# A change to a kernel

A Trainium2 kernel in raw Bass. Each change is traced through the code before it is run; then its result is given, and at the end why.

## The inputs

From the reference program:

~~~python
kernel_name = 'mk_seq_postln_d1_jaxref_r4_5e6651'
_drawn_inputs = setup_inputs
def setup_inputs(seed: int=0):
    np.random.seed(seed)
    _w = jnp.asarray
    def _L0_attn_setup():
        import math
        import jax, jax.numpy as jnp
        import numpy as np
        B, S, DIM, HEADS = (1, 512, 256, 16)
        HEAD_DIM = DIM // HEADS
        key = jax.random.key(seed)
        ks = jax.random.split(key, 6)
        scale = DIM ** (-0.5)
        x = jax.random.normal(ks[0], (B, S, DIM), jnp.float32)
        wq = jax.random.normal(ks[1], (DIM, DIM), jnp.float32) * scale
        wk = jax.random.normal(ks[2], (DIM, DIM), jnp.float32) * scale
        wv = jax.random.normal(ks[3], (DIM, DIM), jnp.float32) * scale
        wo = jax.random.normal(ks[4], (DIM, DIM), jnp.float32) * scale
        pope_bias = -jax.random.uniform(ks[5], (HEADS, HEAD_DIM), jnp.float32) * 3.0
        return {'x': x, 'wq': wq, 'wk': wk, 'wv': wv, 'wo': wo, 'pope_bias': pope_bias}
    _L0_attn_in = _L0_attn_setup()
    def _L0_ffn_setup():
        import math
        import jax, jax.numpy as jnp
        import numpy as np
        D_MODEL = 256
        D_HIDDEN = 1024
        N_EXPERTS = 8
        TOP_K = 2
        CAPACITY_FACTOR = 1.25
        key = jax.random.key(seed)
        ks = jax.random.split(key, 8)
        s = 0.02
        x = jax.random.normal(ks[0], (4, 512, D_MODEL), dtype=jnp.float32)
        router_w = jax.random.normal(ks[1], (D_MODEL, N_EXPERTS), dtype=jnp.float32) * s
        router_b = jnp.zeros((N_EXPERTS,), dtype=jnp.float32)
        w1 = jax.random.normal(ks[2], (N_EXPERTS, D_MODEL, D_HIDDEN), dtype=jnp.float32) * s
        b1 = jnp.zeros((N_EXPERTS, D_HIDDEN), dtype=jnp.float32)
        w2 = jax.random.normal(ks[3], (N_EXPERTS, D_HIDDEN, D_MODEL), dtype=jnp.float32) * s
        b2 = jnp.zeros((N_EXPERTS, D_MODEL), dtype=jnp.float32)
        return {'x': x, 'router_w': router_w, 'router_b': router_b, 'w1': w1, 'b1': b1, 'w2': w2, 'b2': b2}
    _L0_ffn_in = _L0_ffn_setup()
    _d = {'L0_attn_x': _L0_attn_in['x'], 'L0_attn_wq': _L0_attn_in['wq'], 'L0_attn_wk': _L0_attn_in['wk'], 'L0_attn_wv': _L0_attn_in['wv'], 'L0_attn_wo': _L0_attn_in['wo'], 'L0_attn_pope_bias': _L0_attn_in['pope_bias'], 'L0_ffn_router_w': _L0_ffn_in['router_w'], 'L0_ffn_router_b': _L0_ffn_in['router_b'], 'L0_ffn_w1': _L0_ffn_in['w1'], 'L0_ffn_b1': _L0_ffn_in['b1'], 'L0_ffn_w2': _L0_ffn_in['w2'], 'L0_ffn_b2': _L0_ffn_in['b2']}
    _x0 = _d['L0_attn_x']
    _d['L0_attn_x'] = jax.random.normal(jax.random.fold_in(jax.random.key(seed), 1), (4, 1024, 256), dtype=_x0.dtype)
    del _x0
    return _d
def setup_inputs(seed=0):
    import zlib
    import numpy as np
    out = dict(_drawn_inputs(seed))
    spreads = {'L0_ffn_router_b': (0.0, 0.473), 'L0_ffn_b1': (0.0, 0.8), 'L0_ffn_b2': (0.0, 0.4)}
    factors = {}
    for name, (base, spread) in spreads.items():
        noise = np.random.default_rng([zlib.crc32(name.encode()), seed]).standard_normal(out[name].shape)
        drawn = base * np.exp(spread * noise) if base else spread * noise
        out[name] = jnp.asarray(drawn.astype(out[name].dtype))
    for name, factor in factors.items():
        out[name] = (out[name] * factor).astype(out[name].dtype)
    return out
~~~

## The kernel

This version passes the check below. Parts that the changes do not touch are left out, as marked.

~~~python
from contextlib import ExitStack
import concourse.bass as bass
from concourse import mybir
F32 = mybir.dt.float32
F32R = mybir.dt.float32r
BF16 = mybir.dt.bfloat16
I32 = mybir.dt.int32
ALU = mybir.AluOpType
ACT = mybir.ActivationFunctionType
AX = mybir.AxisListType
P = 128
BATCH, SEQ, DIM, HEADS = 4, 1024, 256, 16
HD = DIM // HEADS
EXPERTS, HIDDEN = 8, 1024
TOKENS = BATCH * SEQ
CAP = -(-TOKENS * 5 // (EXPERTS * 4))
SLOTS = EXPERTS * CAP
EPS = 1e-5
PI = 3.1415927410125732
KC = DIM // P
TB = SEQ // P
GH = 4
GROUPS = HEADS // GH
HALF = SEQ // 2
# ... lines 25 to 30 left out
ST = CAP // P
HK = HIDDEN // P
# ... lines 33 to 35 left out
WIDE = TOKEN + 1
# ... lines 37 to 61 left out
    for u, (b, t0, t1) in enumerate(UNITS):
# ... lines 63 to 75 left out
UNITS = [(b, 0, TB) for b in range(BATCH - 1)] + [(BATCH - 1, 0, TB // 2), (BATCH - 1, TB // 2, TB)]
# ... lines 77 to 82 left out
def build(nc, x_d, xT_d, wq_d, wk_d, wv_d, wo_d, bias_d, wr_d, br_d, w1_d, b1_d, w2_d, b2_d,
# ... lines 84 to 87 left out
    number, n = {}, 0
# ... lines 89 to 92 left out
    split_d = nc.dram_tensor("split_scratch", (2, BATCH, 2, HEADS, 2 * HD, SEQ), F32).ap()
    disp_d = nc.dram_tensor("dispatched", (SLOTS, WIDE), F32).ap()
    sum_d = nc.dram_tensor("sum_scratch", (TOKENS + CAP, DIM), F32).ap()
    with ExitStack() as both:
        sb2 = lambda name, shape, dt=F32: both.enter_context(nc.sbuf_tensor(name, shape, dt))
        ident = sb2("ident", [P, P])
        area_k = sb2("area_k", [P, KC * 2 * SEQ])
        area_q = sb2("area_q", [P, 2, 2, SEQ], F32R)
        area_s = sb2("area_s", [P, 2 * 2 * 2 * HALF], F32R)
# ... lines 102 to 108 stand in the diff
    raw1 = area_k[:, 0:KC * HIDDEN].rearrange("p (k n) -> p k n", k=KC)
    raw2 = area_k[:, KC * HIDDEN:].rearrange("p (k n) -> p k n", k=HK)
    w1s = area_s[:].rearrange("p (s k n) -> p s k n", s=2, k=KC)
    w2s = area_q[:].rearrange("p s a n -> p s (a n)").rearrange("p s (k n) -> p s k n", k=HK)
# ... lines 113 to 119 stand in the diff
        area_k, area_q, area_s = areas
        qtrig = sb("qtrig", [P, 2, SEQ])[:]
        ktrig = area_k[:].rearrange("p (k t n) -> p k t n", k=KC, t=2)
        raw1, raw2, w1s, w2s = weight_views(areas)
# ... lines 124 to 158 left out
        onorm = sb("onorm", [P, HALF])
        aTs = [sb(f"aT{i}", [P, KC, SEQ]) for i in range(2)]
# ... lines 161 to 167 stand in the diff
        mask = sb("mask", [P, TB, EXPERTS], BF16)
        before = sb("before", [P, EXPERTS], BF16)
        scatter_idx = sb("scatter_idx", [P, 2, TB], I32)
# ... lines 171 to 176 left out
        s_bias, s_krow = sem("s_bias"), sem("s_krow")
# ... lines 178 to 187 left out
        s_actchain = sem("s_actchain")
        s_angle, s_sin = sem("s_angle"), sem("s_sin")
        s_full, s_free = sem("s_misc_full"), sem("s_misc_free")
# ... lines 191 to 198 left out
        s_ofree, s_norm, s_aT, s_last = sem("s_ofree"), sem("s_onorm"), sem("s_aT"), sem("s_last_tile")
        s_scaled, s_cross = sem("s_scaled"), [sem(f"s_cross{n}") for n in range(2)]
# ... lines 201 to 206 stand in the diff
        block = ctx.enter_context(nc.Block(no_gpsimd_drain=True))
        early = sum(len(jobs.get(s, ())) for s in range(first, 0))
        late = sum(len(jobs.get(s, ())) for s in range(first, NSTEP + 1))
        banks = [misc, *(b[:, n, :] for b in spsum for n in range(2))]
        def bank(job):
            n = number[job]
            if n < early:
                kind, _, i = (*job, 0)[:3]
# ... lines 215 to 239 left out
        rows_ready = [0]
        for u, (_, t0, t1) in enumerate(UNITS):
            rows_ready.append(rows_ready[-1] + ((t1 - t0) // 2 if "pairs" in TAIL[u] else 1))
        def pairs_at(s):
            return [(u, i) for u, (b, t0, t1) in enumerate(UNITS) for i in range((t1 - t0) // 2)
                    if "pairs" in TAIL[u] and s == STEPS * GROUPS * (b + 1) + TAIL[u]["pairs"][i]]
# ... lines 246 to 266 left out
        def store(eng, c, i):
            b, ct, qk, half = c // KC, c % KC, i % 2, i // 2
# ... lines 269 to 282 left out
        def _(sp):
# ... lines 284 to 345 left out
            def gather_heads(blk):
# ... lines 347 to 349 left out
                if b >= 2 and blk % (2 * GROUPS) == 0:
                    sp.wait_ge(s_full, number["tile", b - 2, TB - 1] + 1)
# ... lines 352 to 359 left out
            for grp in range(NG):
# ... lines 361 to 370 left out
                if grp % GROUPS == 0 and b < BATCH - 1:
                    sp.wait_ge(s_full, number["qk", 2 * b + 1, 3] + 1)
                    sp.dma_start(xT, xT_d[b + 1]).then_inc(s_xT, 16)
                if grp % GROUPS == 1 and b:
# ... lines 375 to 377 left out
                    sp.dma_start(ress[b % 2][:, :, 0:DIM], x_d[b]).then_inc(s_res, 16)
                if grp == NG - 1:
                    sp.wait_ge(s_hi, NG * 2)
                    sp.dma_start(raw1, w1_d[0].rearrange("(k p) n -> p k n", p=P)).then_inc(s_w0, 16)
                    sp.dma_start(raw2, w2_d[0].rearrange("(k p) n -> p k n", p=P)).then_inc(s_w0, 16)
                gather_heads(2 * grp)
# ... lines 384 to 390 stand in the diff
            for i in range(2):
# ... lines 392 to 405 left out
            def split_rest(c, i):
# ... lines 407 to 409 left out
                pool.wait_ge(s_full, number["norms", c - 1] + 1)
                pool.tensor_tensor(square[:, i], raw[:], raw[:], ALU.mult).then_inc(s_square, 1)
                pool.wait_ge(s_hi, u + 1)
                pool.tensor_tensor(split[u % 2][:, 1], embs[u % 2][:], split[u % 2][:, 0].bitcast(F32),
                                   ALU.subtract).then_inc(s_split, 1)
                store(pool, c, i)
            def save(u):
                if UNITS[u][0] < BATCH - 1:
                    write_x1(pool, u, s_x1d)
                pool.wait_ge(s_x1, rows_ready[u + 1])
                pool.wait_ge(s_idx, 2 * u + (2 if UNITS[u][0] < BATCH - 1 else 1))
                pool.wait_ge(s_zero, 32)
            def scatter_rows(u, t, k):
                pool.indirect_dma_start(
                    disp_d, bass.IndirectOffsetOnAxis(ap=scatter_idx[:, k, t:t + 1], axis=0),
                    ress[UNITS[u][0] % 2][:, t, :], None, bounds_check=SLOTS - 1,
                    oob_is_err=False).then_inc(s_scat, 16)
            def scatters_at(u, t):
                b, t0, t1 = UNITS[u]
# ... lines 429 to 434 stand in the diff
                        pool.wait_ge(s_idx, 2 * u + 2)
                    for t in tiles:
                        scatter_rows(u, t, k)
            def normalise(blk):
                if blk:
                    pool.wait_ge(s_aT, 16 * GH * blk)
                pool.wait_ge(s_sums, 2 * blk + 2)
                pool.tensor_tensor(onorm[:], oraw[:], oden[:], ALU.mult).then_inc(s_norm, 1)
# ... lines 443 to 445 left out
            for s in range(last + 1):
                for u in splits_at(s):
                    split_rest(u // 4, u % 4)
                if s == 12:
# ... lines 450 to 455 stand in the diff
                        save(u)
                    if b == BATCH - 1 and t == 0:
                        scatter(u, range(t0, t1))
                    for n in scatters_at(u, t):
                        pool.wait_ge(s_score, 2 * s)
# ... lines 461 to 466 stand in the diff
            def chained(ins):
                done[0] += 1
                ins.then_inc(s_actchain, 1)
                act.wait_ge(s_actchain, done[0])
# ... lines 471 to 473 left out
            def softplus(u):
                soft = soft_of(u)
                if u < 4:
                    act.wait_ge(s_full, number["qk", 0, u] + 1)
# ... lines 478 to 481 left out
                act.activation(soft[:], soft[:], ACT.Ln, bias=1.0).then_inc(s_soft, 1)
# ... lines 483 to 485 left out
            def first_values(i):
                act.wait_ge(s_full, number["v", 0, i] + 1)
                act.wait_ge(s_clear, 1)
                src = bank(("v", 0, i))
# ... lines 490 to 492 left out
            def first_batch():
# ... lines 494 to 496 left out
                act.copy(split_of(0)[:, 0], embs[0][:]).then_inc(s_hi, 1)
# ... lines 498 to 503 left out
                act.copy(split_of(2)[:, 0], embs[0][:]).then_inc(s_hi, 1)
# ... lines 505 to 507 left out
                act.copy(split_of(3)[:, 0], embs[1][:]).then_inc(s_hi, 1)
# ... lines 509 to 516 stand in the diff
                    stored(act, NG // 2 - 1, i)
                act.copy(w1s[:, 0], raw1).then_inc(s_whi, 1)
                act.wait_ge(s_score, 2 * (NSTEP - TB))
                act.copy(w2s[:, 0], raw2).then_inc(s_whi, 1)
            def gates_exp(u):
                _, t0, t1 = UNITS[u]
                act.wait_ge(s_logit, u + 1)
                act.activation(rt[:, 0, t0:t1], rt[:, 1, t0:t1], ACT.Exp).then_inc(s_gexp, 1)
            first_batch()
            for s in range(last + 1):
                if s < NSTEP:
                    for u in (2 * s, 2 * s + 1):
# ... lines 529 to 531 left out
                        act.activation(prob[u % NPB][:], spsum[u % NSB][:].rearrange("p a n -> p (a n)"),
                                       ACT.Exp, scale=HD ** -0.5).then_inc(s_exp, 1)
# ... lines 534 to 541 left out
            u = len(UNITS) - 1
            rstd_guess(u)
# ... lines 544 to 552 stand in the diff
                n, kind, i = number[job], job[0], job[-1]
# ... lines 554 to 563 left out
            def x_loaded(b, half):
                if b:
                    pe.wait_ge(s_xT, 16 * b)
                else:
                    pe.wait_ge(s_xfirst[half], 16)
            def run(job):
# ... lines 570 to 572 left out
                if kind == "qk":
                    ct, qk, half = c % KC, i % 2, i // 2
# ... lines 575 to 608 left out
                elif kind == "place":
                    pe.wait_ge(s_mask, c + 1)
                    _, t0, t1 = UNITS[c]
# ... lines 612 to 777 left out
        def _(dve):
            links = [0]
            def link(ins):
                links[0] += 1
                ins.then_inc(s_chain, 1)
                dve.wait_ge(s_chain, links[0])
            counts = {}
            def tell(ins, s):
                counts[s.name] = counts.get(s.name, 0) + 1
                ins.then_inc(s, 1)
                dve.wait_ge(s, counts[s.name])
# ... lines 789 to 810 left out
            def first_product(u):
                qk, half = u % 2, u // 2
# ... lines 813 to 857 left out
            def encode(c, i):
                ct, qk, half = c % KC, i % 2, i // 2
# ... lines 860 to 871 left out
            def read_out(job):
                kind, c, i = (*job, 0)[:3]
                misc = bank(job)
                dve.wait_ge(s_full, number[job] + 1)
# ... lines 876 to 901 left out
                elif kind == "tile":
# ... lines 903 to 906 left out
                    link(dve.tensor_tensor(rt[:, 2, i], misc[:, DIM:TOKEN], xlog[:, b % 2, i], ALU.add))
                    tell(dve.tensor_tensor(res[:, i, 0:DIM], misc[:, 0:DIM], res[:, i, 0:DIM], ALU.add), s_free)
# ... lines 909 to 923 stand in the diff
                tell(dve.tensor_tensor(rt[:, 1, T], rt[:, 0, T], wide(rs[:, 0, T], n), ALU.subtract),
# ... lines 925 to 935 left out
            def last_unit():
                u = len(UNITS) - 1
                b, t0, t1 = UNITS[u]
                T = slice(t0, t1)
                link(dve.tensor_copy(ress[b % 2][:, T, TOKEN], token_no[:, TB * b + t0:TB * b + t1]))
                for t in range(t0, t1):
                    dve.wait_ge(s_last, t - t0 + 1)
# ... lines 943 to 952 stand in the diff
            def norm(u):
                b, t0, t1 = UNITS[u]
# ... lines 955 to 967 stand in the diff
            def top_two(u):
                b, t0, t1 = UNITS[u]
                T, n = slice(t0, t1), t1 - t0
# ... lines 971 to 984 left out
            def slots(u, pos):
                b, t0, t1 = UNITS[u]
                T, n = slice(t0, t1), t1 - t0
# ... lines 988 to 1011 left out
            def sums(part):
                if part == 0:
                    link(dve.stream_shuffle(oden[:], oraw[:], [HD] * 32))
                    return
                half = oden[:, HALF // 2 * (part - 1):HALF // 2 * part]
                tell(dve.reciprocal(half, half), s_sums)
# ... lines 1018 to 1034 left out
            for s in range(last + 1):
# ... lines 1036 to 1057 left out
                    norm(u)
                for u, i in pairs_at(s):
# ... lines 1060 to 1065 stand in the diff
                for part in (slice(0, rows), slice(rows, 2 * rows)):
                    dve.tensor_tensor(parts_w[:, 1, part], raw_w[:, part], parts_w[:, 0, part].bitcast(F32),
                                      ALU.subtract)
def idle_products(pe, bank, square, count):
# ... lines 1070 to 1079 stand in the diff
        sem = lambda name: ctx.enter_context(nc.semaphore(name))
        raw1, raw2, w1s_0, w2s_0 = weight_views(areas)
# ... lines 1082 to 1084 left out
        b2 = sb("b2", [P, EXPERTS, DIM])
        tile_no = sb("tile_no", [P, ST])
        both_rows = sb("rows", [P, 2 * ST * WIDE])
        rows = [both_rows[:, ST * WIDE * i:ST * WIDE * (i + 1)].rearrange("p (t d) -> p t d", t=ST)
# ... lines 1089 to 1117 stand in the diff
        s_b1, s_bias, s_tile = sem("s_b1"), sem("s_bias2"), sem("s_tile")
        s_w1, s_w1hi, s_w1lo = sem("s_w1"), sem("s_w1hi"), sem("s_w1lo")
        s_w2, s_w2hi, s_w2lo = sem("s_w2"), sem("s_w2hi"), sem("s_w2lo")
        s_rows = [sem(f"s_rows{i}") for i in range(2)]
# ... lines 1122 to 1133 stand in the diff
        @block.sync
        def _(sp):
            def load_rows(e):
                if e >= 2:
                    sp.wait_ge(s_index, e - 1)
                sp.dma_start(rows[e % 2], disp_d[e * CAP:(e + 1) * CAP].rearrange("(t p) d -> p t d", p=P)
                             ).then_inc(s_rows[e % 2], 16)
            def load_weights(e):
# ... lines 1142 to 1146 left out
                sp.dma_start(raw2, w2_d[e].rearrange("(k p) n -> p k n", p=P)).then_inc(s_w2, 16)
            for t in range(ST):
                sp.dma_start(rows[0][:, t], disp_d[P * t:P * (t + 1)]).then_inc(s_first[t], 16)
# ... lines 1150 to 1153 left out
            sp.dma_start(b2[:].rearrange("p e d -> p (e d)"), b2_d.to_broadcast((P, EXPERTS * DIM))
                         ).then_inc(s_bias, 16)
# ... lines 1156 to 1190 stand in the diff
                n = ST * e + t
                if e:
# ... lines 1193 to 1200 left out
                ins.then_inc(s_turn, 1)
# ... lines 1202 to 1204 left out
            for e in range(EXPERTS):
                if e:
                    pe.wait_ge(s_w1lo, KC * e)
                for m in range(HK):
                    n = HK * e + m
                    if n >= 2:
                        pe.wait_ge(s_gelu, n - 1)
                    for h in range(2):
                        if m == 0:
                            pe.wait_ge(s_turned, ST * e + -(-CH * (h + 1) // P))
# ... lines 1215 to 1220 left out
                    ins.then_inc(s_h, 1)
                if e:
                    pe.wait_ge(s_w2lo, KC * e)
                for t in range(ST):
                    if e + 1 < EXPERTS:
                        for tt in TURNS[t]:
# ... lines 1227 to 1233 stand in the diff
                        for i, (a, b) in enumerate(TERMS):
                            ins = pe.matmul(yp[n % 2][:, 0:DIM], hids[:, a, m, P * t:P * (t + 1)],
                                            w2s[e % 2][:, b, m, :], start=m == 0 and i == 0,
                                            stop=m == HK - 1 and i == 2)
                    ins.then_inc(s_y, 1)
        @block.scalar
        def _(act):
            def first_half(e):
                act.wait_ge(s_w1, 16 * e)
                if e >= 2:
                    act.wait_ge(s_h, HK * (e - 1))
                act.copy(w1s[e % 2][:, 0], raw1).then_inc(s_w1hi, 1)
            def second_half(e):
                act.wait_ge(s_w2, 16 * e)
# ... lines 1248 to 1253 stand in the diff
                for m in range(HK):
                    n = HK * e + m
                    act.wait_ge(s_h, n + 1)
                    if n >= NH:
# ... lines 1258 to 1293 stand in the diff
            def link(ins):
                links[0] += 1
                ins.then_inc(s_chain, 1)
                dve.wait_ge(s_chain, links[0])
            def turned(e, t):
                n = ST * e + t
                if t == 0 and e >= 2:
                    dve.wait_ge(s_h, HK * (e - 1))
# ... lines 1302 to 1308 stand in the diff
                k = t % KC
                if t < KC:
                    dve.wait_ge(s_w1hi, e)
                    dve.tensor_tensor(w1s[e % 2][:, 1, k], raw1[:, k], w1s[e % 2][:, 0, k].bitcast(F32),
                                      ALU.subtract).then_inc(s_w1lo, 1)
# ... lines 1314 to 1319 left out
            def index(e):
                if e:
                    dve.wait_ge(s_rows[e % 2], 16 * ((e + 1) // 2))
                else:
                    dve.wait_ge(s_tile, 16)
# ... lines 1325 to 1387 stand in the diff
    import concourse.bacc as bacc
# ... lines 1389 to 1434 left out
~~~

## The check

Each version is built for the chip and then run in the instruction-level simulator with its race detector on. The run must end, and the outputs must be finite and agree with the reference within bounds. A version can fail by a data race, a semaphore race, a deadlock, NaN or inf, wrong values, a read of memory that it has not written, or a refusal by the build. The simulator fills memory that was never written with NaN and refuses most reads of bytes that still belong to an earlier tile.

## Change 1, to the kernel above

~~~diff
--- before.py
+++ after.py
@@ -102,7 +102,7 @@
         areas = (area_k, area_q, area_s)
         attention(nc, jobs, soft_at, number, first, last, x_d, xT_d, wq_d, wk_d, wv_d, wo_d, bias_d, wr_d,
                   br_d, trig_d, ident_d, tri_d, blocks_d, rev_d, base_d, blank_d, number_d, wop_d, woz_d, w1_d,
-                  w2_d, split_d, disp_d, sum_d, ident, areas)
+                  w2_d, split_d, disp_d, sum_d, ident, areas, out)
         experts(nc, w1_d, b1_d, w2_d, b2_d, tile_d, disp_d, sum_d, ident, areas, out)
 def weight_views(areas):
     area_k, area_q, area_s = areas
@@ -113,7 +113,7 @@
     return raw1, raw2, w1s, w2s
 def attention(nc, jobs, soft_at, number, first, last, x_d, xT_d, wq_d, wk_d, wv_d, wo_d, bias_d, wr_d, br_d,
               trig_d, ident_d, tri_d, blocks_d, rev_d, base_d, blank_d, number_d, wop_d, woz_d, w1_d, w2_d,
-              split_d, disp_d, sum_d, ident, areas):
+              split_d, disp_d, sum_d, ident, areas, out):
     with ExitStack() as ctx:
         sb = lambda name, shape, dt=F32: ctx.enter_context(nc.sbuf_tensor(name, shape, dt))
         sem = lambda name: ctx.enter_context(nc.semaphore(name))
@@ -161,7 +161,9 @@
         ress = [sb(f"res{i}", [P, TB, WIDE]) for i in range(2)]
         stats = sb("stats", [P, TB, 6])
         mv = sb("mv", [P, TB, 2])
-        lnt = sb("lnt", [P, 5, TB])
+        lnt = sb("lnt", [P, 5, 2, TB])
+        again = sb("again", [P, BATCH, TB])
+        plain = [sb(f"plain{i}", [P, 2, DIM]) for i in range(2)]
         xlog = sb("xlog", [P, 2, TB, EXPERTS])
         rt = sb("rt", [P, 12, TB, EXPERTS])
         rs = sb("rs", [P, 16, TB])
@@ -201,6 +203,10 @@
         s_var, s_rstd, s_x1 = sem("s_var"), sem("s_rstd"), sem("s_x1")
         s_logit, s_gexp, s_mask, s_idx = sem("s_logit"), sem("s_gexp"), sem("s_mask"), sem("s_idx")
         s_scat, s_x1d, s_x1l = sem("s_scat"), sem("s_x1d"), sem("s_x1d_last")
+        s_again, s_plain = sem("s_again"), sem("s_plain")
+        s_scaled_pair, s_base_last = sem("s_scaled_pair"), sem("s_base_last")
+        s_base = [sem(f"s_base{i}") for i in range(2)]
+        last_plain = aTs[0].rearrange("p k n -> p (k n)").rearrange("p (t d) -> p t d", t=TB)
         g_full, g_free, g_row = sem("s_gen_full"), sem("s_gen_free"), sem("s_gen_row")
         GEN = 2 * GH * TB
         NCONST = 8
@@ -384,7 +390,10 @@
             for u in range(len(UNITS)):
                 if UNITS[u][0] == BATCH - 1:
                     write_x1(sp, u, s_x1l)
+            sp.wait_ge(s_plain, 1)
+            sp.dma_start(out[BATCH - 1].rearrange("(t p) d -> p t d", p=P), last_plain).then_inc(s_base_last, 16)
             sp.wait_ge(s_x1l, 16 * (len(UNITS) - BATCH + 1))
+            sp.wait_ge(s_base_last, 16)
         @block.gpsimd
         def _(pool):
             pool.memset(row_ones[:].bitcast(F32), 1.0).then_inc(s_krow, 1)
@@ -429,6 +438,19 @@
                 if b == BATCH - 1:
                     return ()
                 return [n for n in range(2 * t0, 2 * t1) if t == 2 + 2 * n]
+            def plain_pair(u, i):
+                b, n = UNITS[u][0], TB // 2 * UNITS[u][0] + i
+                pool.wait_ge(s_x1, rows_ready[u] + i + 1)
+                pool.wait_ge(s_again, b + 1)
+                if n >= 2:
+                    pool.wait_ge(s_base[n % 2], 16 * (n // 2))
+                for t in range(2):
+                    ins = pool.tensor_scalar(plain[n % 2][:, t, :], ress[b % 2][:, 2 * i + t, 0:DIM],
+                                             again[:, b, 2 * i + t:2 * i + t + 1], None, ALU.mult)
+                ins.then_inc(s_scaled_pair, 1)
+                pool.wait_ge(s_scaled_pair, n + 1)
+                pool.dma_start(out[b, 2 * P * i:2 * P * (i + 1)].rearrange("(t p) d -> p t d", p=P),
+                               plain[n % 2][:]).then_inc(s_base[n % 2], 16)
             def scatter(u, tiles):
                 for k in range(2):
                     if k:
@@ -450,6 +472,9 @@
                     clear_slots()
                 if (blk := sums_at(s, 2)) is not None:
                     normalise(blk)
+                for u, i in pairs_at(s - 1):
+                    if UNITS[u][0] < BATCH - 1:
+                        plain_pair(u, i)
                 for u, (b, t0, t1) in enumerate(UNITS):
                     t = s - (STEPS * GROUPS * (b + 1) + TAIL[u]["place"])
                     if t == 0:
@@ -461,6 +486,8 @@
                         scatter_rows(u, n // 2, n % 2)
             pool.wait_ge(s_scat, 16 * 2 * TB * BATCH)
             pool.wait_ge(s_x1d, 16 * (BATCH - 1))
+            for i in range(2):
+                pool.wait_ge(s_base[i], 16 * TB // 4 * (BATCH - 1))
         @block.scalar
         def _(act):
             done = [0]
@@ -509,8 +536,8 @@
             def rstd_guess(u):
                 _, t0, t1 = UNITS[u]
                 act.wait_ge(s_var, u + 1)
-                chained(act.activation(lnt[:, 1, t0:t1], lnt[:, 0, t0:t1], ACT.Ln))
-                act.activation(lnt[:, 2, t0:t1], lnt[:, 1, t0:t1], ACT.Exp, scale=-0.5).then_inc(s_rstd, 1)
+                chained(act.activation(lnt[:, 1, :, t0:t1], lnt[:, 0, :, t0:t1], ACT.Ln))
+                act.activation(lnt[:, 2, :, t0:t1], lnt[:, 1, :, t0:t1], ACT.Exp, scale=-0.5).then_inc(s_rstd, 1)
             def weight_halves():
                 act.wait_ge(s_w0, 32)
                 for i in range(4):
@@ -544,9 +571,15 @@
             act.wait_ge(s_scaled, 1)
             for t in range(TB // 2, TB):
                 ins = act.activation(ress[(BATCH - 1) % 2][:, t, 0:DIM], last_bank(t)[:, 0:DIM], ACT.Identity,
-                                     bias=rs[:, 7, t:t + 1], scale=lnt[:, 4, t:t + 1])
+                                     bias=rs[:, 7, t:t + 1], scale=lnt[:, 4, 0, t:t + 1])
             ins.then_inc(s_x1, 1)
             gates_exp(u)
+            act.wait_ge(s_again, BATCH)
+            act.wait_ge(s_x1, rows_ready[-1])
+            act.wait_ge(s_full, number["tile", BATCH - 2, TB - 1] + 1)
+            for t in range(TB):
+                ins = act.mul(last_plain[:, t, :], ress[(BATCH - 1) % 2][:, t, 0:DIM], again[:, BATCH - 1, t:t + 1])
+            ins.then_inc(s_plain, 1)
         @block.tensor
         def _(pe):
             def begin(job):
@@ -909,15 +942,21 @@
                     link(dve.bn_stats(stats[:, i, :], res[:, i, 0:DIM]))
                     link(dve.bn_aggr(mv[:, i, :], stats[:, i, :]))
                     if i + 1 == t1:
-                        tell(dve.tensor_scalar(lnt[:, 0, t0:t1], mv[:, t0:t1, 1], EPS, None, ALU.add), s_var)
+                        tell_variances(slice(t0, t1))
                 elif kind == "place":
                     _, t0, t1 = UNITS[c]
                     slots(c, misc[:, 0:(t1 - t0) * EXPERTS].rearrange("p (t e) -> p t e", e=EXPERTS))
+            def tell_variances(T):
+                link(dve.tensor_scalar(lnt[:, 0, 1, T], mv[:, T, 1], 1 + EPS, EPS * EPS, ALU.mult, ALU.add))
+                tell(dve.tensor_scalar(lnt[:, 0, 0, T], mv[:, T, 1], EPS, None, ALU.add), s_var)
+            def second_scale(b):
+                link(dve.tensor_tensor(again[:, b], lnt[:, 4, 1], lnt[:, 0, 0], ALU.mult))
+                tell(dve.tensor_tensor(again[:, b], again[:, b], lnt[:, 4, 0], ALU.mult), s_again)
             def wide(a, n):
                 return a.unsqueeze(2).to_broadcast((P, n, EXPERTS))
             def logits(t0, t1):
                 T, n = slice(t0, t1), t1 - t0
-                link(dve.tensor_tensor(rt[:, 0, T], rt[:, 2, T], wide(lnt[:, 4, T], n), ALU.mult))
+                link(dve.tensor_tensor(rt[:, 0, T], rt[:, 2, T], wide(lnt[:, 4, 0, T], n), ALU.mult))
                 link(dve.tensor_tensor(rt[:, 0, T], rt[:, 0, T],
                                        br[:].unsqueeze(1).to_broadcast((P, n, EXPERTS)), ALU.add))
                 link(dve.tensor_reduce(rs[:, 0, T], rt[:, 0, T], AX.X, ALU.max))
@@ -943,10 +982,10 @@
                     link(dve.bn_stats(stats[:, t, :], last_bank(t)[:, 0:DIM]))
                     link(dve.bn_aggr(mv[:, t, :], stats[:, t, :]))
                     link(dve.tensor_tensor(rt[:, 2, t], last_bank(t)[:, DIM:TOKEN], xlog[:, b % 2, t], ALU.add))
-                tell(dve.tensor_scalar(lnt[:, 0, T], mv[:, T, 1], EPS, None, ALU.add), s_var)
+                tell_variances(T)
                 dve.wait_ge(s_rstd, u + 1)
-                newton(dve, link, lnt[:, :, T])
-                tell(dve.scalar_tensor_tensor(rs[:, 7, T], mv[:, T, 0], -1.0, lnt[:, 4, T], ALU.mult, ALU.mult),
+                newton(dve, link, lnt[:, :, :, T])
+                tell(dve.scalar_tensor_tensor(rs[:, 7, T], mv[:, T, 0], -1.0, lnt[:, 4, 0, T], ALU.mult, ALU.mult),
                      s_scaled)
                 logits(t0, t1)
                 top_two(u)
@@ -955,13 +994,15 @@
                 link(dve.tensor_copy(ress[b % 2][:, t0:t1, TOKEN],
                                      token_no[:, TB * UNITS[u][0] + t0:TB * UNITS[u][0] + t1]))
                 dve.wait_ge(s_rstd, u + 1)
-                newton(dve, link, lnt[:, :, t0:t1])
+                newton(dve, link, lnt[:, :, :, t0:t1])
                 logits(t0, t1)
+                if b < BATCH - 1:
+                    second_scale(b)
             def norm_pair(u, i):
                 t0, res = UNITS[u][1] + 2 * i, ress[UNITS[u][0] % 2]
                 for t in (t0, t0 + 1):
                     ins = dve.tensor_scalar(res[:, t, 0:DIM], res[:, t, 0:DIM], mv[:, t, 0:1],
-                                            lnt[:, 4, t:t + 1], ALU.subtract, ALU.mult)
+                                            lnt[:, 4, 0, t:t + 1], ALU.subtract, ALU.mult)
                     if t == t0:
                         link(ins)
                 tell(ins, s_x1)
@@ -1060,6 +1101,7 @@
                     norm_pair(u, i)
                 if (u := tail_at(s, "top")) is not None:
                     top_two(u)
+            second_scale(BATCH - 1)
             for n, (raw_w, parts_w) in enumerate(((raw1, w1s), (raw2, w2s))):
                 dve.wait_ge(s_whi, n + 1)
                 rows = raw_w.shape[1] // 2
@@ -1070,10 +1112,10 @@
     for _ in range(count):
         pe.matmul(bank, square[:], square[:], start=True, stop=True)
 def newton(dve, link, lnt):
-    link(dve.tensor_tensor(lnt[:, 3, :], lnt[:, 2, :], lnt[:, 2, :], ALU.mult))
-    link(dve.tensor_tensor(lnt[:, 3, :], lnt[:, 3, :], lnt[:, 0, :], ALU.mult))
-    link(dve.tensor_scalar(lnt[:, 3, :], lnt[:, 3, :], -0.5, 1.5, ALU.mult, ALU.add))
-    link(dve.tensor_tensor(lnt[:, 4, :], lnt[:, 2, :], lnt[:, 3, :], ALU.mult))
+    link(dve.tensor_tensor(lnt[:, 3], lnt[:, 2], lnt[:, 2], ALU.mult))
+    link(dve.tensor_tensor(lnt[:, 3], lnt[:, 3], lnt[:, 0], ALU.mult))
+    link(dve.tensor_scalar(lnt[:, 3], lnt[:, 3], -0.5, 1.5, ALU.mult, ALU.add))
+    link(dve.tensor_tensor(lnt[:, 4], lnt[:, 2], lnt[:, 3], ALU.mult))
 def experts(nc, w1_d, b1_d, w2_d, b2_d, tile_d, disp_d, sum_d, ident, areas, out):
     with ExitStack() as ctx:
         sb = lambda name, shape, dt=F32: ctx.enter_context(nc.sbuf_tensor(name, shape, dt))
@@ -1089,29 +1131,19 @@
                 for i in range(2)]
         gate = [sb(f"gate{i}", [P, ST]) for i in range(2)]
         extra = sb("extra", [P, ST])
-        add_idx = [sb(f"add_idx{i}", [P, ST], I32) for i in range(2)]
+        add_idx = [sb(f"add_idx{i}", [P, ST], I32) for i in range(3)]
         xe = [sb(f"xe{i}", [P, 2, KC, CAP], F32R) for i in range(2)]
         NH = 3
         hraw = [sb(f"hraw{i}", [P, CAP]) for i in range(NH)]
         hid = sb("hid", [P, 2 * HK * CAP], F32R)
         hids = hid[:].rearrange("p (s k n) -> p s k n", s=2, k=HK)
-        biased = [sb(f"biased{i}", [P, DIM]) for i in range(2)]
+        others = sb("others", [P, ST, DIM])
         eo = [sb(f"eo{i}", [P, ST, DIM]) for i in range(2)]
-        area_k = areas[0]
-        half = KC * SEQ
-        y = [area_k[:, half * i:half * (i + 1)].rearrange("p (t d) -> p t d", t=TB) for i in range(2)]
-        y += [b2[:].rearrange("p e d -> p (e d)")[:, 0:TB * DIM].rearrange("p (t d) -> p t d", t=TB),
-              both_rows[:, 0:TB * DIM].rearrange("p (t d) -> p t d", t=TB)]
-        stats = [sb(f"stats2_{i}", [P, TB, 6]) for i in range(2)]
-        mv = sb("mv2", [P, BATCH, TB, 2])
-        lnt = [sb(f"lnt2_{b}", [P, 6, TB]) for b in range(BATCH)]
-        CHUNKS = [(0, 0, TB // 2), (0, TB // 2, TB)]
-        CHUNKS += [(b, 0, TB) for b in range(1, BATCH - 1)]
-        CHUNKS += [(BATCH - 1, 0, TB // 2), (BATCH - 1, TB // 2, TB)]
-        def share(n, eighths):
-            _, t0, t1 = CHUNKS[n]
-            return range(*(t0 + (t1 - t0) * i // 8 for i in eighths))
-        POOL_SHARE, ACT_SHARE = (0, 3), (3, 8)
+        stats = sb("stats2", [P, ST, 6])
+        mv = [sb(f"mv2_{i}", [P, ST, 2]) for i in range(2)]
+        lnt = [sb(f"lnt2_{i}", [P, 6, ST]) for i in range(2)]
+        rows_out = out.rearrange("b s d -> (b s) d")
+        LAST = EXPERTS - 1
         hp = [ctx.enter_context(nc.psum_tensor(f"hp{i}", [P, 2, HALF], F32)) for i in range(2)]
         yp = [ctx.enter_context(nc.psum_tensor(f"yp{i}", [P, HALF], F32)) for i in range(2)]
         tp = [ctx.enter_context(nc.psum_tensor(f"tp{i}", [P, HALF], F32)) for i in range(2)]
@@ -1122,12 +1154,10 @@
         s_first = [sem(f"s_first_rows{t}") for t in range(ST)]
         s_turn, s_xhi, s_turned = sem("s_turn"), sem("s_xhi"), sem("s_turned")
         s_h, s_gelu, s_hhi, s_hid = sem("s_h"), sem("s_gelu"), sem("s_hhi"), sem("s_hid")
-        s_y, s_biased, s_eo, s_add = sem("s_y"), sem("s_biased"), sem("s_eo"), sem("s_add")
-        s_index = sem("s_index")
-        s_donep = sem("s_done_pool")
-        s_load = [sem(f"s_load{n}") for n in range(len(CHUNKS))]
-        s_var, s_rstd = sem("s_var2"), sem("s_rstd2")
-        s_shift, s_donea, s_out = sem("s_shift"), sem("s_done_act"), sem("s_out")
+        s_y, s_z, s_index = sem("s_y"), sem("s_z"), sem("s_index")
+        s_gather = [sem(f"s_gather{t}") for t in range(ST)]
+        s_sum, s_out = sem("s_sum"), sem("s_out")
+        s_var, s_rstd, s_shift, s_final = sem("s_var2"), sem("s_rstd2"), sem("s_shift"), sem("s_final")
         s_chain, s_actchain = sem("s_chain2"), sem("s_actchain2")
         block = ctx.enter_context(nc.Block())
         TURNS = ((0,), (1,), (2,), (3,), (4,))
@@ -1156,35 +1186,51 @@
             for e in range(2, EXPERTS):
                 load_rows(e)
                 load_weights(e)
-            sp.wait_ge(s_add, 16 * ST * EXPERTS)
-            for n, (b, t0, t1) in enumerate(CHUNKS):
-                sp.dma_start(y[b][:, t0:t1, :],
-                             sum_d[b * SEQ + P * t0:b * SEQ + P * t1].rearrange("(p t) d -> p t d", p=P)
-                             ).then_inc(s_load[n], 16)
-            for n, (b, t0, t1) in enumerate(CHUNKS):
-                sp.wait_ge(s_donea, n + 1)
-                sp.wait_ge(s_donep, n + 1)
-                sp.dma_start(out[b, P * t0:P * t1].rearrange("(p t) d -> p t d", p=P),
-                             y[b][:, t0:t1, :]).then_inc(s_out, 16)
-            sp.wait_ge(s_out, 16 * len(CHUNKS))
         @block.gpsimd
         def _(pool):
+            def gather_sums(e, t):
+                pool.indirect_dma_start(
+                    others[:, t, :], None, sum_d,
+                    bass.IndirectOffsetOnAxis(ap=add_idx[e % 3][:, t:t + 1], axis=0),
+                    bounds_check=TOKENS + CAP - 1).then_inc(s_gather[t], 16)
+            def store_sums(e, t):
+                pool.wait_ge(s_z, ST * e + t + 1)
+                pool.indirect_dma_start(
+                    sum_d, bass.IndirectOffsetOnAxis(ap=add_idx[e % 3][:, t:t + 1], axis=0),
+                    eo[e % 2][:, t, :], None, bounds_check=TOKENS + CAP - 1).then_inc(s_sum, 16)
+            def store_outputs(e, t):
+                pool.wait_ge(s_final, e + 1 if e < LAST else LAST + t + 1)
+                if t == 0 and e:
+                    pool.wait_ge(s_out, 16 * ST * e)
+                pool.indirect_dma_start(
+                    rows_out, bass.IndirectOffsetOnAxis(ap=add_idx[e % 3][:, t:t + 1], axis=0),
+                    eo[e % 2][:, t, :], None, bounds_check=TOKENS - 1, oob_is_err=False).then_inc(s_out, 16)
             for e in range(EXPERTS):
+                if e:
+                    store_sums(e - 1, ST - 1)
+                if e >= 2:
+                    store_outputs(e - 2, 2)
+                    store_outputs(e - 2, 3)
                 pool.wait_ge(s_index, e + 1)
                 if e:
-                    pool.wait_ge(s_add, 16 * ST * e)
+                    pool.wait_ge(s_sum, 16 * ST * e)
+                    pool.wait_ge(s_z, ST * e)
                 for t in range(ST):
-                    pool.wait_ge(s_eo, ST * e + t + 1)
-                    pool.indirect_dma_start(
-                        sum_d, bass.IndirectOffsetOnAxis(ap=add_idx[e % 2][:, t:t + 1], axis=0),
-                        eo[e % 2][:, t, :], None, bounds_check=TOKENS + CAP - 1,
-                        compute_op=ALU.add).then_inc(s_add, 16)
-            for n, (b, _, _) in enumerate(CHUNKS):
-                pool.wait_ge(s_shift, n + 1)
-                for t in share(n, POOL_SHARE):
-                    ins = pool.tensor_scalar(y[b][:, t, :], y[b][:, t, :], lnt[b][:, 4, t:t + 1],
-                                             lnt[b][:, 5, t:t + 1], ALU.mult, ALU.add)
-                ins.then_inc(s_donep, 1)
+                    pool.wait_ge(s_h, HK * e + 2 + t)
+                    gather_sums(e, t)
+                if e >= 2:
+                    pool.wait_ge(s_h, HK * (e + 1))
+                    store_outputs(e - 2, 4)
+                for t in range(ST - 1):
+                    if e < LAST:
+                        store_sums(e, t)
+                    if e and t >= 2:
+                        store_outputs(e - 1, t - 2)
+            for t in range(2, ST):
+                store_outputs(LAST - 1, t)
+            for t in range(ST):
+                store_outputs(LAST, t)
+            pool.wait_ge(s_out, 16 * ST * EXPERTS)
         @block.tensor
         def _(pe):
             def turn(e, t):
@@ -1227,7 +1273,7 @@
                             turn(e + 1, tt)
                     n = ST * e + t
                     if n >= 2:
-                        pe.wait_ge(s_biased, n - 1)
+                        pe.wait_ge(s_z, n - 1)
                     for m in range(HK):
                         if t == 0:
                             pe.wait_ge(s_hid, HK * e + m + 1)
@@ -1248,6 +1294,26 @@
                 if e >= 2:
                     act.wait_ge(s_y, ST * (e - 1))
                 act.copy(w2s[e % 2][:, 0], raw2).then_inc(s_w2hi, 1)
+            def turned_high(e, t):
+                n = ST * e + t
+                if t == 0 and e >= 2:
+                    act.wait_ge(s_h, HK * (e - 1))
+                act.wait_ge(s_turn, n + 1)
+                act.copy(xe[e % 2][:, 0, :, P * t:P * (t + 1)],
+                         tp[n % 2][:, 0:DIM].rearrange("p (k n) -> p k n", k=KC)).then_inc(s_xhi, 1)
+            def rstd_guess(n, e, T):
+                act.wait_ge(s_var, n + 1)
+                act.activation(lnt[e % 2][:, 1, T], lnt[e % 2][:, 0, T], ACT.Ln).then_inc(s_actchain, 1)
+                act.wait_ge(s_actchain, n + 1)
+                act.activation(lnt[e % 2][:, 2, T], lnt[e % 2][:, 1, T], ACT.Exp, scale=-0.5).then_inc(s_rstd, 1)
+            def normalise(n, e, tiles):
+                act.wait_ge(s_shift, n + 1)
+                if e < LAST:
+                    act.wait_ge(s_sum, 16 * ST * (e + 1))
+                for t in tiles:
+                    ins = act.activation(eo[e % 2][:, t, :], eo[e % 2][:, t, :], ACT.Identity,
+                                         bias=lnt[e % 2][:, 5, t:t + 1], scale=lnt[e % 2][:, 4, t:t + 1])
+                ins.then_inc(s_final, 1)
             act.preload_act_table(ACT.Gelu)
             act.wait_ge(s_b1, 16)
             for e in range(EXPERTS):
@@ -1258,36 +1324,27 @@
                         act.wait_ge(s_hid, n - NH + 1)
                     act.activation(hraw[n % NH][:].rearrange("p (h n) -> p h n", h=2), hp[n % 2][:, :, 0:CH],
                                    ACT.Gelu, bias=b1[:, e, m:m + 1]).then_inc(s_gelu, 1)
+                    if m == 0 and e:
+                        act.wait_ge(s_y, ST * e)
+                    act.wait_ge(s_gelu, n + 1)
+                    act.copy(hids[:, 0, m], hraw[n % NH][:]).then_inc(s_hhi, 1)
                     if e + 1 < EXPERTS and m == 5:
                         first_half(e + 1)
-                if e + 1 < EXPERTS:
-                    second_half(e + 1)
+                if e:
+                    act.preload_act_table_set("natural_log_exp_and_others")
+                    rstd_guess(e - 1, e - 1, slice(0, ST))
                 for t in range(ST):
-                    act.wait_ge(s_biased, ST * e + t + 1)
-                    if t == 0 and e >= 2:
-                        act.wait_ge(s_add, 16 * ST * (e - 1))
-                    act.mul(eo[e % 2][:, t, :], biased[(ST * e + t) % 2][:],
-                            gate[e % 2][:, t:t + 1]).then_inc(s_eo, 1)
-            act.preload_act_table_set("natural_log_exp_and_others")
-            def rstd_guess(n):
-                b, t0, t1 = CHUNKS[n]
-                act.wait_ge(s_var, n + 1)
-                act.activation(lnt[b][:, 1, t0:t1], lnt[b][:, 0, t0:t1], ACT.Ln).then_inc(s_actchain, 1)
-                act.wait_ge(s_actchain, n + 1)
-                act.activation(lnt[b][:, 2, t0:t1], lnt[b][:, 1, t0:t1], ACT.Exp,
-                               scale=-0.5).then_inc(s_rstd, 1)
-            def normalise(n):
-                b = CHUNKS[n][0]
-                act.wait_ge(s_shift, n + 1)
-                for t in share(n, ACT_SHARE):
-                    ins = act.activation(y[b][:, t, :], y[b][:, t, :], ACT.Identity,
-                                         bias=lnt[b][:, 5, t:t + 1], scale=lnt[b][:, 4, t:t + 1])
-                ins.then_inc(s_donea, 1)
-            for n in range(len(CHUNKS) + 1):
-                if n < len(CHUNKS):
-                    rstd_guess(n)
-                if n:
-                    normalise(n - 1)
+                    if e + 1 < EXPERTS:
+                        turned_high(e + 1, t)
+                        if t == 0:
+                            second_half(e + 1)
+                    if e and t == 2:
+                        normalise(e - 1, e - 1, range(ST))
+                if e and e + 1 < EXPERTS:
+                    act.preload_act_table(ACT.Gelu)
+            for t in range(ST):
+                rstd_guess(LAST + t, LAST, slice(t, t + 1))
+                normalise(LAST + t, LAST, (t,))
         @block.vector
         def _(dve):
             links = [0]
@@ -1302,7 +1359,8 @@
                 dve.wait_ge(s_turn, n + 1)
                 src = tp[n % 2][:, 0:DIM].rearrange("p (k n) -> p k n", k=KC)
                 hi, lo = (xe[e % 2][:, i, :, P * t:P * (t + 1)] for i in range(2))
-                dve.tensor_copy(hi, src).then_inc(s_xhi, 1)
+                if e == 0:
+                    dve.tensor_copy(hi, src).then_inc(s_xhi, 1)
                 dve.wait_ge(s_xhi, n + 1)
                 dve.tensor_tensor(lo, src, hi.bitcast(F32), ALU.subtract).then_inc(s_turned, 1)
             def remainder(e, t):
@@ -1325,63 +1383,66 @@
                     for t in range(ST):
                         dve.wait_ge(s_first[t], 16)
                 token = rows[e % 2][:, :, TOKEN]
-                if e >= 2:
-                    dve.wait_ge(s_add, 16 * ST * (e - 1))
+                if e >= 3:
+                    dve.wait_ge(s_out, 16 * ST * (e - 2))
                 link(dve.tensor_copy(gate[e % 2][:], rows[e % 2][:, :, GATES + e]))
                 link(dve.scalar_tensor_tensor(extra[:], token, float(TOKENS), tile_no[:],
                                               ALU.is_ge, ALU.mult))
-                dve.tensor_tensor(add_idx[e % 2][:], extra[:], token, ALU.add).then_inc(s_index, 1)
+                dve.tensor_tensor(add_idx[e % 3][:], extra[:], token, ALU.add).then_inc(s_index, 1)
                 dve.wait_ge(s_index, e + 1)
+            def variance(e, t):
+                link(dve.bn_stats(stats[:, t, :], eo[e % 2][:, t, :]))
+                link(dve.bn_aggr(mv[e % 2][:, t, :], stats[:, t, :]))
+            def tell_variances(n, e, T):
+                dve.tensor_scalar(lnt[e % 2][:, 0, T], mv[e % 2][:, T, 1], EPS, None, ALU.add).then_inc(s_var, 1)
+                dve.wait_ge(s_var, n + 1)
+            def scale_and_shift(n, e, T):
+                dve.wait_ge(s_rstd, n + 1)
+                newton(dve, link, lnt[e % 2][:, :, T])
+                dve.scalar_tensor_tensor(lnt[e % 2][:, 5, T], mv[e % 2][:, T, 0], -1.0, lnt[e % 2][:, 4, T],
+                                         ALU.mult, ALU.mult).then_inc(s_shift, 1)
+            def sums(e, t):
+                n, g = ST * e + t, gate[e % 2][:, t:t + 1]
+                if n == 0:
+                    dve.wait_ge(s_bias, 16)
+                dve.wait_ge(s_gather[t], 16 * (e + 1))
+                link(dve.scalar_tensor_tensor(others[:, t, :], b2[:, e, :], g, others[:, t, :], ALU.mult, ALU.add))
+                if t == 0 and e >= 2:
+                    dve.wait_ge(s_out, 16 * ST * (e - 1))
+                dve.wait_ge(s_y, n + 1)
+                dve.scalar_tensor_tensor(eo[e % 2][:, t, :], yp[n % 2][:, 0:DIM], g, others[:, t, :],
+                                         ALU.mult, ALU.add).then_inc(s_z, 1)
+                dve.wait_ge(s_z, n + 1)
             for t in range(ST):
                 turned(0, t)
             for e in range(EXPERTS):
                 for m in range(HK):
                     n = HK * e + m
-                    dve.wait_ge(s_gelu, n + 1)
+                    dve.wait_ge(s_hhi, n + 1)
                     if m == 0 and e:
                         dve.wait_ge(s_y, ST * e)
-                    dve.tensor_copy(hids[:, 0, m], hraw[n % NH][:]).then_inc(s_hhi, 1)
-                    dve.wait_ge(s_hhi, n + 1)
                     dve.tensor_tensor(hids[:, 1, m], hraw[n % NH][:], hids[:, 0, m].bitcast(F32),
                                       ALU.subtract).then_inc(s_hid, 1)
                     if m == 1:
                         index(e)
+                    if e and 2 <= m < 2 + ST:
+                        variance(e - 1, m - 2)
+                if e:
+                    tell_variances(e - 1, e - 1, slice(0, ST))
                 for t in range(ST):
                     if e + 1 < EXPERTS:
                         for tt in TURNS[t]:
                             turned(e + 1, tt)
                         remainder(e + 1, t)
-                    n = ST * e + t
-                    dve.wait_ge(s_y, n + 1)
-                    if n == 0:
-                        dve.wait_ge(s_bias, 16)
-                    if n >= 2:
-                        dve.wait_ge(s_eo, n - 1)
-                    dve.tensor_tensor(biased[n % 2][:], yp[n % 2][:, 0:DIM], b2[:, e, :], ALU.add
-                                      ).then_inc(s_biased, 1)
-            def variances(n):
-                b, t0, t1 = CHUNKS[n]
-                dve.wait_ge(s_load[n], 16)
-                for t in range(t0, t1):
-                    ins = dve.bn_stats(stats[n % 2][:, t, :], y[b][:, t, :])
-                link(ins)
-                for t in range(t0, t1):
-                    ins = dve.bn_aggr(mv[:, b, t, :], stats[n % 2][:, t, :])
-                link(ins)
-                dve.tensor_scalar(lnt[b][:, 0, t0:t1], mv[:, b, t0:t1, 1], EPS, None, ALU.add
-                                  ).then_inc(s_var, 1)
-                dve.wait_ge(s_var, n + 1)
-            def scale_and_shift(n):
-                b, t0, t1 = CHUNKS[n]
-                dve.wait_ge(s_rstd, n + 1)
-                newton(dve, link, lnt[b][:, :, t0:t1])
-                dve.scalar_tensor_tensor(lnt[b][:, 5, t0:t1], mv[:, b, t0:t1, 0], -1.0,
-                                         lnt[b][:, 4, t0:t1], ALU.mult, ALU.mult).then_inc(s_shift, 1)
-            for n in range(len(CHUNKS) + 1):
-                if n < len(CHUNKS):
-                    variances(n)
-                if n:
-                    scale_and_shift(n - 1)
+                    sums(e, t)
+                    if e and t == 1:
+                        scale_and_shift(e - 1, e - 1, slice(0, ST))
+                    if e == LAST:
+                        variance(e, t)
+                        tell_variances(LAST + t, e, slice(t, t + 1))
+                        if t:
+                            scale_and_shift(LAST + t - 1, e, slice(t - 1, t))
+            scale_and_shift(LAST + ST - 1, LAST, slice(ST - 1, ST))
 def kernel(L0_attn_x, L0_attn_wq, L0_attn_wk, L0_attn_wv, L0_attn_wo, L0_attn_pope_bias,
            L0_ffn_router_w, L0_ffn_router_b, L0_ffn_w1, L0_ffn_b1, L0_ffn_w2, L0_ffn_b2):
     import numpy as np
~~~

### Trace

1. Hunks in order.
- `out` is passed to `attention`.
- `lnt` becomes `[P, 5, 2, TB]`; `again` and `plain` (2 x 2 KiB) are new; `last_plain` is a view of `aTs[0]`; six semaphores are added.
- sp stores `last_plain` to `out[3]`.
- Pool gets `plain_pair` and a closing wait on `s_base`.
- ScalarE: `rstd_guess` covers two rows, and a scaling into `last_plain` is appended.
- VectorE: `tell_variances`, `second_scale`, and re-indexed `lnt`.
- `newton` indexes without the trailing colon.
- Experts: `biased`, the `y` views, `CHUNKS` and the accumulate DMA go. In come `others`, a third `add_idx`, gathers from `sum_d`, stores to `sum_d`, and indirect stores to `out`. `hids` high halves and `xe` high halves (e >= 1) move to ScalarE. The final normalisation runs per expert.

2. Is the arithmetic of `again` right? With variance v, x1 = (r-m)/sqrt(v+EPS), whose variance is v/(v+EPS). A second normalisation multiplies x1 by sqrt(v+EPS)/sqrt(v(1+EPS)+EPS^2). `lnt[:, 0, 1]` is `mv * (1 + EPS) + EPS * EPS`, row 4,1 is its inverse root, and row 0,0 times row 4,0 is sqrt(v+EPS). These agree. The mean of x1 is zero, so no shift is needed.

3. `plain_pair` counts. n = 4b+i runs 0..11. n=0 and 1 do not wait; n=2 waits `s_base[0] >= 16`; n=11 waits `s_base[1] >= 80`, five earlier stores. The final wait is 16*8//4*3 = 96, six stores per parity. The `s_scaled_pair` wait comes before each DMA. A Pool instruction completes only after all eight cores are done, and each core serves its queue FIFO, so the second `tensor_scalar`'s increment covers the first.

4. Can a reload of `ress[b % 2]` overtake the new Pool read? The waits ahead of that load are left out. Pool waits on `s_scaled_pair` before going on, and unit u's scatters follow up to t=32 steps after "place". Any wait on those scatters would therefore also cover the read. The printed lines show no counterexample.

5. Batch 3. `second_scale(BATCH - 1)` comes after the VectorE loop, so both halves of `lnt` are written. ScalarE waits `s_again >= 4` and `s_x1 >= rows_ready[-1]`; VectorE does not depend on the scaling after that. `last_plain` overwrites `aTs[0]`, last used by batch 2 (the gather's `b - 2` wait points to alternation), and the `number["tile", BATCH - 2, TB - 1] + 1` wait closes it. The size matches: 2*1024 = 8*256. sp waits `s_plain` and then `s_base_last`, so the base output has landed before the experts write `out`.

6. `hids` on ScalarE. Gelu n signals `s_gelu`, is waited for, then copied with `s_hhi`; VectorE waits `s_hhi >= n+1`. Overwriting for expert e waits `s_y >= 5e` on ScalarE. Reuse of `hraw[n % 3]` waits `s_hid`, which follows VectorE's read. PE waits `s_hid`, which implies the high half. Ordered.

7. `xe` high half. VectorE makes `s_xhi` 1..5 for expert 0; ScalarE makes 6 onward, each after `s_turn >= n+1`. Could ScalarE's increment meet an earlier VectorE wait? The sixth turn comes in expert 0's second phase, after PE waited `s_turned` for all five tiles. No. WAR on `xe` has `s_h >= 8(e-1)` on both engines.

8. Pool sequence. e=0: index 1, gathers 0..4, sum stores 0..3. e=1: sum store (0,4), wait `s_sum >= 80` and `s_z >= 5`, gathers, sum stores, outputs (0,0),(0,1). e=2: (1,4); outputs (0,2),(0,3); gathers; output (0,4); then (1,0),(1,1). e=7: sum store (6,4); outputs (5,2),(5,3),(5,4),(6,0),(6,1). Afterwards (6,2..4) and (7,0..4). That is 40 output stores, and the wait is 640.

9. Ordering in DRAM. A token's later expert must gather the earlier one's sum: `s_sum >= 80e` precedes the gathers. Its `out` row must be written last: at t=0 `s_out >= 80e` precedes. Within one expert the token rows are distinct, and empty rows take TOKENS + slot number, so unordered stores and gathers of different tiles touch different rows. At these two waits on Pool, no increment beyond the awaited total can be in flight, since the next group starts only after the same wait.

10. Buffers. `add_idx[e % 3]` rewrite waits `s_out >= 80(e-2)`: experts through e-3 are complete. `others[:, t]` rewrite waits `s_z >= 5e`. `eo[e % 2]` rewrite waits `s_out >= 80(e-1)`. In-place `normalise` waits `s_sum >= 80(e+1)` and `s_shift`, which follows the variance reads. `lnt` rows 3..5 for e are written after `sums(e+1, 0)`, which waited for expert e-1's outputs.

11. Is there a cycle? For e=2: VectorE `sums(2, 0)` waits for output (0,4), whose Pool waits are `s_h` 24 and `s_final` 1. `normalise(0)` ran in ScalarE's e=1 at t=2, after `scale_and_shift(0)` following `sums(1, 1)`. All are earlier work. `normalise(1)` in e=2 waits `s_sum >= 160`, stored at the start of Pool's e=2. PE tile 2 waits `s_z >= 11`, from `sums(2, 0)`. No edge returns.

12. The last expert. VectorE at t=1 does `scale_and_shift(6)`, freeing ScalarE's `normalise(6)`; then variance 8, then `scale_and_shift(7)` waiting `s_rstd` 8. ScalarE's `rstd_guess(7)` needs `s_var` 8, told at t=0. The chain continues to 11: `s_var`, `s_rstd`, `s_shift` and `s_final` each reach 12. Good.

13. Does a gather read unwritten `sum_d` tail rows? Empty slots use rows 4096..4735. Their initial writer, if any, is in omitted lines. The old accumulate DMA also read its destination there, as the Trainium skill's DMA page says accumulates do, but that is not proof of initialisation. If NaN came in, `bounds_check=TOKENS - 1, oob_is_err=False` keeps it out of `out`; a check on the way remains a risk.

14. Legality and space. Pool touches only SBUF and DRAM; each VectorE sum has one PSUM operand; the DMAs do not cast. Experts sum to roughly 186 KB against about 208 KiB. Attention grows by some 4.3 KiB, and its total cannot be formed.

15. Weighing: no certain fault appears. Residual risks are the `sum_d` tail and attention's space. The riskiest new access is the gather from `sum_d` after another expert's store, closed by `pool.wait_ge(s_sum, 16 * ST * e)`. The forecast is a pass.

Verdict before the run: it passes the check (chance of passing: 79 in 100).

### Result

The version passed the check. It also gave the right result on a Trainium2 chip.

## Why change 1 passed

A near version failed with a semaphore race:

~~~text
SemaphoreRace: Pool (I-928) waits for semaphore $176 s_base >= 16, which can be met by Pool (I-915) (incremented it to 16) and also by Pool (I-921) (incremented it to 32): on hardware the wait may pass after either.
~~~

From that version to this one (the hunks that bear on the fault; 4 others are left out):

~~~diff
--- before.py
+++ after.py
@@ -205,5 +205,6 @@
         s_scat, s_x1d, s_x1l = sem("s_scat"), sem("s_x1d"), sem("s_x1d_last")
         s_again, s_plain = sem("s_again"), sem("s_plain")
-        s_scaled_pair, s_base, s_base_last = sem("s_scaled_pair"), sem("s_base"), sem("s_base_last")
+        s_scaled_pair, s_base_last = sem("s_scaled_pair"), sem("s_base_last")
+        s_base = [sem(f"s_base{i}") for i in range(2)]
         last_plain = aTs[0].rearrange("p k n -> p (k n)").rearrange("p (t d) -> p t d", t=TB)
         g_full, g_free, g_row = sem("s_gen_full"), sem("s_gen_free"), sem("s_gen_row")
@@ -443,5 +444,5 @@
                 pool.wait_ge(s_again, b + 1)
                 if n >= 2:
-                    pool.wait_ge(s_base, 16 * (n - 1))
+                    pool.wait_ge(s_base[n % 2], 16 * (n // 2))
                 for t in range(2):
                     ins = pool.tensor_scalar(plain[n % 2][:, t, :], ress[b % 2][:, 2 * i + t, 0:DIM],
@@ -450,5 +451,5 @@
                 pool.wait_ge(s_scaled_pair, n + 1)
                 pool.dma_start(out[b, 2 * P * i:2 * P * (i + 1)].rearrange("(t p) d -> p t d", p=P),
-                               plain[n % 2][:]).then_inc(s_base, 16)
+                               plain[n % 2][:]).then_inc(s_base[n % 2], 16)
             def scatter(u, tiles):
                 for k in range(2):
@@ -486,5 +487,6 @@
             pool.wait_ge(s_scat, 16 * 2 * TB * BATCH)
             pool.wait_ge(s_x1d, 16 * (BATCH - 1))
-            pool.wait_ge(s_base, 16 * TB // 2 * (BATCH - 1))
+            for i in range(2):
+                pool.wait_ge(s_base[i], 16 * TB // 4 * (BATCH - 1))
         @block.scalar
         def _(act):
~~~

The place most easily broken is reuse of the two `plain` buffers in `plain_pair`. Pair n=2 overwrites `plain[0]`, which the DMA of n=0 may still be reading, while the DMA of n=1 is also in flight.

The near version counted both on one `s_base`. At n=2 it waited `16 * (n - 1)` = 16, and the message says that I-915 (to 16) and I-921 (to 32) can each meet that wait. They are likely the stores of n=0 and n=1. The deciding rule is in the message and in the Trainium skill's page on DMA: engines finish independently, so two DMAs in flight on one semaphore can fill its count before the older has landed; use one semaphore per in-flight slot.

The passing version has `pool.wait_ge(s_base[n % 2], 16 * (n // 2))`. At n=2, only n=0 has been issued on `s_base[0]`, so 16 means that store finished. At n=4 it waits for 32, and n=2 was issued only after n=0 had completed. Each parity has at most one store outstanding when its wait runs, through n=11, which waits for 80. The closing waits ask 96 on each, six stores.

The trace in hindsight. The forecast was right. Step 3 covered the deciding place: it counted 80 and 96 correctly, but never asked whether another store in flight could meet the wait, so it missed why two semaphores are needed. Step 9 asked that question for the experts' DMAs only.

Step 10 is false where it says "In-place `normalise` waits `s_sum >= 80(e+1)`": the code has `if e < LAST`, so expert 7 does not wait on it, and needs none, having no `sum_d` store. Its sentence on `lnt` rows 3..5 is also false for expert 7, which has no `sums(8, 0)`: they are written in the e=7 loop and, for tile 4, right behind it, all after `sums(7, 0)` waited `s_out >= 480`, which covers expert 5, the earlier user of `lnt[1]`.

Steps 4, 5 and 13 rested on left-out lines: the `ress` reload, the use of `aTs[0]`, the `sum_d` tail. Step 14 could not form attention's space total. The build and run settle the space and show no fault from the other three in this program.

To carry over. When a change adds DMAs that alternate between two buffers, check that a wait for one buffer's DMA cannot be met by the other's increments while both are in flight, and not only that the totals agree.
